# Earlier schedule for the per-block relation sums and their copy-out in the edge-tile pipeline, with new positions for the tiles fetched row by row

A Trainium2 kernel in raw Bass, reviewed for correctness before it was run.

## The reference

~~~python
import numpy as np
import jax
import jax.numpy as jnp
def _softmax(x, axis=-1):
    return jax.nn.softmax(x, axis=axis)
def _gelu(x):
    return jax.nn.gelu(x, approximate=True)
def _silu(x):
    return jax.nn.silu(x)
def _sigmoid(x):
    return jax.nn.sigmoid(x)
def _layernorm(x, axis=-1, eps=1e-05):
    m = jnp.mean(x, axis=axis, keepdims=True)
    v = jnp.var(x, axis=axis, keepdims=True)
    return (x - m) / jnp.sqrt(v + eps)
def _scatter_add(tgt, idx, src, axis=0):
    return tgt.at[idx].add(src)
def _segment_sum(src, seg, n):
    return jax.ops.segment_sum(src, seg, n)
kernel_name = 'mk_gnn_resnorm_d1_gnn_r8_1375a5'
def setup_inputs(seed: int=0):
    np.random.seed(seed)
    _w = jnp.asarray
    def _rec_inputs():
        import jax
        import jax.numpy as jnp
        _gk = jax.random.key(seed)
        x = -0.000202 + 1 * jax.random.normal(jax.random.fold_in(_gk, 1), (6250, 128), jnp.float32)
        _s = jax.random.randint(jax.random.fold_in(_gk, 2), (50000,), 0, 6250, jnp.int32)
        _d = jax.random.randint(jax.random.fold_in(_gk, 3), (50000,), 0, 6250, jnp.int32)
        _loop = jnp.arange(6250, dtype=jnp.int32)
        src = jnp.concatenate([_s, _d, _loop])
        dst = jnp.concatenate([_d, _s, _loop])
        _o = jnp.argsort(dst, stable=True)
        src = src[_o]
        dst = dst[_o]
        edge_type_40 = jax.random.randint(jax.random.fold_in(_gk, 13), (106250,), 0, 40, jnp.int32)
        return (x, src, dst, edge_type_40)
    x, src, dst, edge_type_40 = _rec_inputs()
    def _L0_gnn_setup():
        import jax, jax.numpy as jnp
        import numpy as np
        N, E, D, R = (6250, 200000, 128, 40)
        DIFFUSION_STEPS = 1
        key = jax.random.key(seed)
        ks = jax.random.split(key, 8)
        return {'h': jax.random.normal(ks[0], (N, D), dtype=jnp.float32), 'rFeatures': jax.random.normal(ks[1], (R, D), dtype=jnp.float32), 'relation_weights': jax.random.normal(ks[2], (R, D, D), dtype=jnp.float32) * (1.0 / np.sqrt(D)), 'loop_weight': jax.random.normal(ks[3], (D, D), dtype=jnp.float32) * (1.0 / np.sqrt(D)), 'norm': jax.random.uniform(ks[4], (N, 1), dtype=jnp.float32), 'edge_src': jax.random.randint(ks[5], (E,), 0, N, dtype=jnp.int32), 'edge_dst': jax.random.randint(ks[6], (E,), 0, N, dtype=jnp.int32), 'edge_type': jax.random.randint(ks[7], (E,), 0, R, dtype=jnp.int32)}
    _L0_gnn_all = _L0_gnn_setup()
    _L0_gnn_in = {k: v for k, v in _L0_gnn_all.items() if k in ('rFeatures', 'relation_weights', 'loop_weight')}
    del _L0_gnn_all
    return {'x': x, 'src': src, 'dst': dst, 'edge_type_40': edge_type_40, 'L0_gnn_rFeatures': _L0_gnn_in['rFeatures'], 'L0_gnn_relation_weights': _L0_gnn_in['relation_weights'], 'L0_gnn_loop_weight': _L0_gnn_in['loop_weight']}
def reference(x, src, dst, edge_type_40, L0_gnn_rFeatures, L0_gnn_relation_weights, L0_gnn_loop_weight):
    import jax
    import jax.numpy as jnp
    def _L0_gnn_ref(h, rFeatures, relation_weights, loop_weight, norm, edge_src, edge_dst, edge_type):
        import jax, jax.numpy as jnp
        import numpy as np
        N, E, D, R = (6250, 200000, 128, 40)
        DIFFUSION_STEPS = 1
        n, d = h.shape
        r = relation_weights.shape[0]
        seg = edge_dst.astype(jnp.int32) * r + edge_type.astype(jnp.int32)
        for _ in range(DIFFUSION_STEPS):
            S = jax.ops.segment_sum(h[edge_src], seg, num_segments=n * r).reshape(n, r, d)
            cnt = jax.ops.segment_sum(jnp.ones(edge_src.shape, h.dtype), seg, num_segments=n * r).reshape(n, r)
            agg = jnp.einsum('nrd,rdf->nf', S, relation_weights) + cnt @ rFeatures
            h = agg * norm
        h = jax.nn.relu(h + h @ loop_weight)
        return h
    deg = jnp.maximum(jax.ops.segment_sum(jnp.ones(dst.shape, jnp.float32), dst, num_segments=6250), 1.0)
    deg_isqrt = deg ** (-0.5)
    x = _layernorm(x + _L0_gnn_ref(x, L0_gnn_rFeatures, L0_gnn_relation_weights, L0_gnn_loop_weight, deg_isqrt[:, None], src, dst, edge_type_40), axis=-1)
    return x
_drawn_inputs = setup_inputs
def setup_inputs(seed=0):
    import zlib
    import numpy as np
    out = dict(_drawn_inputs(seed))
    spreads = {}
    factors = {}
    for name, (base, spread) in spreads.items():
        noise = np.random.default_rng([zlib.crc32(name.encode()), seed]).standard_normal(out[name].shape)
        drawn = base * np.exp(spread * noise) if base else spread * noise
        out[name] = jnp.asarray(drawn.astype(out[name].dtype))
    for name, factor in factors.items():
        out[name] = (out[name] * factor).astype(out[name].dtype)
    return out
~~~

## The kernel before

This version passed the check below.

Parts that the change does not touch are left out, as marked.

~~~python
from contextlib import ExitStack
import concourse.bass as bass
from concourse import mybir
ALU = mybir.AluOpType
AX = mybir.AxisListType
F32 = mybir.dt.float32
BF16 = mybir.dt.bfloat16
FP16 = mybir.dt.float16
I32 = mybir.dt.int32
F32R = mybir.dt.float32r
P = 128
N, E, D, R = 6250, 106250, 128, 40
EPS = 1e-05
BANK = 512
BLOCK = P
BLOCKS = -(-N // BLOCK)
LAST_ROWS = N - (BLOCKS - 1) * BLOCK
TPB = 17
TILES = BLOCKS * TPB
FULL = E // P
REST = E - FULL * P
assert TILES * P >= E
WIN = 12
COLS = R + 1
SEGS = 4
SEG = BLOCK + WIN
AHEAD = 7
BEHIND = 5
COLS_T = TILES + TPB
POS = 20
POS_LOAD = 4
ROW_LOAD = 16
ROUND_SHIFT = 10
ROUND_MULT = -(-(1 << ROUND_SHIFT) // SEGS)
assert all(b * ROUND_MULT >> ROUND_SHIFT == b // SEGS for b in range(BLOCKS + 1))
HOTS = 8
HALF = 8
HALVES = [range(0, HALF), range(HALF, TPB)]
BANKS = 6
assert AHEAD >= BANKS and HOTS > AHEAD
PAIR = 2
assert HALF % PAIR == 0
SAFE = 6
SUMS_FROM = 13
SUMS_LATE = 12
LAST_LATE = 8
LAST_SUMS_FROM = 11
LAST_SHARE = 3
DEG_AT = 16
FOLD_RELS = 4
FOLDS = [[R]] + [list(range(r, r + FOLD_RELS)) for r in range(0, R, FOLD_RELS)]
FOLD_TILES = [4 + 2 * g for g in range(len(FOLDS))]
SUM_ORDER = [R] + list(range(R))
LN_STEPS = 9
W_LOAD = 5
W_LOADS = R // W_LOAD + 1
CHECKS = 7
CLEARS = range(0, 1), range(1, 2)
USED = -(-E // P)
RAW = 2 * TPB
GROUPS = -(-TPB // 2)
HIGH_AHEAD = 4
LOW_AHEAD = 3
LAST = BLOCKS - 1
FREE_W = 25
PLAIN_BLOCKS = 5
PLAIN = PLAIN_BLOCKS * TPB
BY_ROW = [i * TPB + TPB // 2 for i in range(7, BLOCKS - 1, 5)] + [-(-E // P) - 1]
BY_ROW_BUFS = 8
X_ROWS = N // P
X_LEFT = N - P * X_ROWS
STAGE = 4
STAGES = X_ROWS // STAGE + 1
assert X_ROWS % STAGE == 0
STAGE_AT = {0: (1, 4, 7, 10, 13, 16), 1: (2, 5, 8, 11, 14)}
STAGED_FIRST = 2
G_NODES = 448
G_CHUNKS = BLOCKS * BLOCK // G_NODES
G_RELS = 4
G_GROUPS = R // G_RELS
G_SETUP = 2
G_STEPS = 3 + R + 3 * G_CHUNKS
assert G_CHUNKS * G_NODES == BLOCKS * BLOCK and G_GROUPS * G_RELS == R
PARTS = 2
assert STAGED_FIRST + sum(len(v) for v in STAGE_AT.values()) == STAGES and PLAIN_BLOCKS >= 4
assert USED > LAST * TPB + SUMS_FROM and R % W_LOAD == 0 and FREE_W % W_LOAD == 0
def bank_of(t):
    return t % BANKS
def build(nc, x, src_main, src_by_tile, src_rest, dst_main, dst_rest, type_main, type_rest, r_features, relation_w, loop_w, out):
    with ExitStack() as ctx:
        x_parts = nc.dram_tensor("x_parts", [N, PARTS * D], F32, kind="Internal").ap()
        def sb(name, shape, dt):
            return ctx.enter_context(nc.sbuf_tensor(name, shape, dt))
        def psum(name, shape, dt=F32):
            return ctx.enter_context(nc.psum_tensor(name, shape, dt))
        def sem(name):
            return ctx.enter_context(nc.semaphore(name))
        w_all = sb("w", [P, COLS * D + 1], F32)
        w = w_all[:, 0:COLS * D].rearrange("p (r d) -> p r d", d=D)
        w_counts = w_all[:, R * D:]
        loop = sb("loop", [P, D], F32)
        ident = sb("ident", [P, P], F32)
        ones = sb("ones", [P, P], F32)
        src = sb("src", [P, COLS_T], I32)
        dst_f = sb("dst_f", [P, COLS_T], F32)
        typ_f = sb("typ_f", [P, COLS_T], F32)
        rel_f = sb("rel_f", [P, COLS_T], F32)
        key_f = sb("key_f", [P, COLS_T], F32)
        pos = sb("pos", [1, BLOCKS * POS], I32)
        iota = sb("iota", [P, R * WIN], FP16)
        ring = sb("ring", [P, COLS, SEGS * SEG], F32)
        def pieces(flat):
            at = 0
            while True:
                cols = yield (flat[:, at - cols:at] if at else None)
                at += cols
                assert at <= flat.shape[1]
        def pieces_in(flat):
            made = pieces(flat)
            next(made)
            return made.send
        piece = pieces_in(w[:, 0:FREE_W, :].rearrange("p r d -> p (r d)"))
        dst, typ = (piece(COLS_T).bitcast(I32) for _ in range(2))
        head, head_next, head_seg, head_off, head_gap, blk_i, rounds, pos_2d = (
            piece(POS)[0:BLOCKS].bitcast(I32) for _ in range(8))
        after = piece(TILES)
        iota_i = piece(R * WIN).bitcast(I32)
        zeros = sb("zeros", [P, COLS, WIN], F32)
        worst = sb("worst", [P, CHECKS], F32)
        broken = sb("broken", [P, CHECKS], F32)
        broken_sum = sb("broken_sum", [1, 1], F32)
        general = sb("general", [1, 4], I32)
        piece = pieces_in(ring[:].rearrange("p r n -> p (r n)"))
        g_agg, g_cnt = piece(BLOCKS * BLOCK), piece(BLOCKS * BLOCK)
        g_rows, g_rows_t, g_msg, g_type = (piece(P) for _ in range(4))
        g_hot, g_mask, g_from = piece(G_NODES), piece(R), piece(G_CHUNKS)
        g_src = sb("g_src", [P, 1], I32)
        raw = sb("raw", [P, RAW, D], F32)
        rows = sb("rows", [P, TPB, PARTS, D], F32R)
        x_in = sb("x_in", [P, 2, STAGE, D], F32)
        x_out = sb("x_out", [P, 2, STAGE, PARTS, D], F32R)
        by_row = x_out.rearrange("p h n c d -> p (h n) c d")
        by_row_src = x_in[0:1].rearrange("o h n d -> o (h n) d").bitcast(I32)
        hot = sb("hot", [P, HOTS, R * WIN], F32R)
        hot_node = sb("hot_node", [P, TPB, WIN], BF16)
        hot_type = sb("hot_type", [P, TPB, P], BF16)
        deg = sb("deg", [P, 1], F32)
        deg_root = sb("deg_root", [P, 1], F32)
        var_eps = sb("var_eps", [P, 1], F32)
        var_root = sb("var_root", [P, 1], F32)
        norm = sb("norm", [P, 1], F32)
        fin_sb = sb("fin_sb", [P, D + 1], F32)
        h_sb = sb("h_sb", [P, D], F32)
        x_blk = sb("x_blk", [P, D], F32)
        y_sb = sb("y_sb", [P, D], F32)
        y_sum = sb("y_sum", [P, 1], F32)
        y_mid = sb("y_mid", [P, D], F32)
        rstd = sb("rstd", [P, 1], F32)
        out_sb = sb("out_sb", [P, D], F32)
        banks = [psum(f"win_ps{b}", [P, BANK]) for b in range(BANKS)]
        win_ps = [b[:, 0:COLS * WIN].rearrange("p (r n) -> p r n", n=WIN) for b in banks]
        agg_ps = [psum(f"agg_ps{h}", [P, BANK]) for h in range(2)]
        def sums_of(c):
            return agg_ps[c % 2][:, 0:D + 1]
        last_count_ps = banks[0][0:LAST_ROWS, 0:1]
        g_prod_ps = banks[5]
        g_turn_ps, g_agg_ps, g_cnt_ps = (
            banks[b][:, 0:n] for b, n in ((2, P), (3, G_NODES), (4, G_NODES)))
# ... lines 169 to 208 left out
        gather_issued = sem("gather_issued")
        by_row_src_loaded = [sem(f"by_row_src_loaded{j}") for j in range(len(BY_ROW))]
        by_row_landed = [sem(f"by_row_landed{j}") for j in range(len(BY_ROW))]
        gathered = [sem(f"gathered{k}") for k in range(TPB)]
        types_ready = sem("types_ready")
# ... lines 214 to 231 left out
        def known(i, low):
            return not isinstance(i, int) or i >= low
        def known_less(i, high):
            return not isinstance(i, int) or i < high
        def seg_start(eng, block):
# ... lines 237 to 244 left out
        def tiles_of(i):
            return min(TPB, USED - i * TPB) if isinstance(i, int) else TPB
        def gathers_into(k, t):
            return len([n for n in range(k, t + 1, TPB) if n not in BY_ROW])
        def rows_in_tile(t):
            return min(P, E - t * P)
        def group_of(t):
            return t // TPB * GROUPS + t % TPB // 2
        def pair_ahead(i, k, by):
            j = k // 2 + by
            return (i, j) if j < GROUPS else (i + 1, j - GROUPS)
        def stage_rows(n):
            if n == STAGES - 1:
# ... lines 258 to 271 left out
        def window(eng, regs, i, k):
            if k % POS_LOAD == 0:
                n = min(POS_LOAD, TPB - k)
                at = i * POS + k
                eng.load(regs[k:k + n], pos[0:1, at:at + n] if isinstance(i, int) else pos[0:1, bass.ds(at, n)])
            return eng.snap(regs[k], min_val=0, max_val=SEGS * SEG - WIN)
        def path(eng, in_order, in_general):
# ... lines 279 to 291 left out
        def column(t):
            return slice(t, t + 1) if isinstance(t, int) else bass.ds(t, 1)
        def nodes(c):
            return slice(c * BLOCK, (c + 1) * BLOCK) if isinstance(c, int) else bass.ds(c * BLOCK, BLOCK)
        def g_finish(eng, step):
            step(3, False, False, False, True)
            with eng.Fori(4, BLOCKS + 1) as i:
                step(i, False, False, False, True)
            for i in range(BLOCKS + 1, BLOCKS + 3):
                step(i, False, False, False, True)
        block = ctx.enter_context(nc.Block())
        @block.sync
        def _(sp):
# ... lines 305 to 312 left out
            def stage_load(n):
                p, rows_each, of, _ = stage_rows(n)
                to = x_in[0:p, n % 2, 0:rows_each]
                sp.dma_start(to if rows_each > 1 else to.rearrange("p n d -> p (n d)"), of).then_inc(stage_loaded[n % 2], 16)
            def stage_store(n):
                p, rows_each, _, to = stage_rows(n)
                of = x_out[0:p, n % 2, 0:rows_each].bitcast(F32)
                sp.wait_ge(stage_low, n + 1)
                sp.dma_start(to, of.rearrange("p n c d -> p n (c d)") if rows_each > 1 else of.rearrange(
                    "p n c d -> p (n c d)")).then_inc(staged[n % 2], 16)
            for n in range(STAGED_FIRST):
# ... lines 324 to 337 left out
            def in_order():
# ... lines 339 to 346 left out
                index = [sp.alloc_register(f"sp_row{n}") for n in range(ROW_LOAD)]
                for j, t in enumerate(BY_ROW):
                    sp.wait_ge(by_row_src_loaded[j], 16)
                    if j >= BY_ROW_BUFS:
                        sp.wait_ge(tile_done, BY_ROW[j - BY_ROW_BUFS] + 1)
                    for p in range(rows_in_tile(t)):
                        if p % ROW_LOAD == 0:
# ... lines 354 to 356 left out
                        sp.dma_start(by_row[p:p + 1, j % BY_ROW_BUFS].rearrange("p c d -> p (c d)").bitcast(F32),
                                     x_parts[bass.ds(row, 1), :]).then_inc(by_row_landed[j], 16)
                    if j + BY_ROW_BUFS < len(BY_ROW):
                        load_by_row_src(j + BY_ROW_BUFS)
            def load_by_row_src(j):
                t = BY_ROW[j]
                of = src_by_tile[t:t + 1, :] if t < FULL else src_rest.rearrange("p o -> o p")
                sp.dma_start(by_row_src[0:1, j % BY_ROW_BUFS, 0:rows_in_tile(t)], of).then_inc(
                    by_row_src_loaded[j], 16)
# ... lines 366 to 371 left out
        def _(pool):
# ... lines 373 to 379 left out
            nc.gpsimd.memset(ones[:], 1.0)
            nc.gpsimd.memset(ident[:], 0.0).then_inc(const_done, 1)
            nc.gpsimd.iota(iota_i, pattern=[[1, R * WIN]], base=0, channel_multiplier=0)
            nc.gpsimd.iota(blk_i, pattern=[[0, POS]], base=0, channel_multiplier=1).then_inc(iota_done, 1)
            pool.wait_ge(const_done, 1)
            nc.gpsimd.affine_select(out=ident[:], in_=ident[:], compare_op=ALU.not_equal, fill=1.0, base=0,
                                    pattern=[[-1, P]], channel_multiplier=1).then_inc(const_done, 1)
            def gather(t):
                if t in BY_ROW:
                    return
                k = t % TPB
                at_least(pool, gathered[k], gathers_into(k, t - 1) * 16)
                n = rows_in_tile(t)
                if t >= PLAIN:
                    if t == PLAIN:
                        for h in range(2):
                            pool.wait_ge(staged[h], len(range(h, STAGES, 2)) * 16)
                    pool.wait_ge(tile_done, t - TPB + 1)
                    pool.indirect_dma_start(
                        rows[0:n, k].rearrange("p c d -> p (c d)").bitcast(F32), None, x_parts,
                        bass.IndirectOffsetOnAxis(ap=src[0:n, t:t + 1], axis=0), engine_sem=gather_issued).then_inc(
                            gathered[k], 16)
                    return
                if t >= RAW:
                    pool.wait_ge(low_done, group_of(t - RAW) + 1)
                pool.indirect_dma_start(
                    raw[:, t % RAW], None, x, bass.IndirectOffsetOnAxis(ap=src[:, t:t + 1], axis=0),
                    engine_sem=gather_issued).then_inc(gathered[k], 16)
            pool.wait_ge(first_src_loaded, 16)
            for t in range(TPB):
                gather(t)
            def in_order():
                pool.wait_ge(src_loaded, 2 * 16)
                for t in range(TPB, USED):
                    gather(t)
            def g_gather():
                pool.indirect_dma_start(g_rows, None, x, bass.IndirectOffsetOnAxis(ap=g_src[:], axis=0)).then_inc(
                    g_gathered, 16)
            def in_general():
                for k in range(TPB):
                    pool.wait_ge(gathered[k], 16)
                pool.wait_ge(g_step, G_SETUP)
                pool.wait_ge(g_idx, 16)
                g_gather()
                want, then = (pool.alloc_register(f"g_want{n}") for n in range(2))
                pool.reg_mov(then, 2 * 16)
                with pool.Fori(1, TILES):
                    pool.reg_mov(want, then)
                    pool.wait_ge(g_idx, want)
                    pool.reg_add(then, want, 16)
                    g_gather()
            path(pool, in_order, in_general)
        @block.scalar
        def _(act):
            act.wait_ge(padded, 2)
            for t, skip in ((head, 0), (head_next, 1)):
                whole_blocks, more = divmod(FULL - skip, TPB)
                act.dma_start(t[0:whole_blocks, 0:TPB], dst_main[0, skip:skip + whole_blocks * TPB].rearrange(
                    "(b k) -> b k", k=TPB)).then_inc(heads_loaded, 16)
                act.dma_start(t[whole_blocks:whole_blocks + 1, 0:more], dst_main[
                    0:1, skip + whole_blocks * TPB:FULL]).then_inc(heads_loaded, 16)
                act.dma_start(t[whole_blocks:whole_blocks + 1, more:more + 1], dst_rest[0:1, :]).then_inc(heads_loaded, 16)
            act.wait_ge(zeros_done, 1)
            clear_ring(nc.scalar.copy, CLEARS[1])
            def stage_high_part(n):
                act.wait_ge(stage_loaded[n % 2], (n // 2 + 1) * 16)
                if n >= 2:
                    act.wait_ge(staged[n % 2], n // 2 * 16)
                p, rows_each, _, _ = stage_rows(n)
                nc.scalar.copy(x_out[0:p, n % 2, 0:rows_each, 0], x_in[0:p, n % 2, 0:rows_each]).then_inc(stage_high, 1)
            def high(i, j):
                at, whole = pair_rows(i, j)
                for k in range(at.start, at.stop):
                    act.wait_ge(gathered[k], (i + 1) * 16)
                nc.scalar.copy(rows[:, at, 0], whole).then_inc(high_done, 1)
            regs = [act.alloc_register(f"act_pos{k}") for k in range(TPB)]
            def step(i, tiles, sums, late, fin):
                if tiles and isinstance(i, int):
                    act.wait_ge(pos_ready, 16)
                for k in range(TPB):
                    if tiles and k < tiles_of(i):
                        t = i * TPB + k
                        if k % 2 == 0:
                            ahead, j = pair_ahead(i, k, HIGH_AHEAD)
                            if isinstance(ahead, int) and ahead < PLAIN_BLOCKS:
                                high(ahead, j)
                        if k == 0:
                            if isinstance(i, int) and i == 0:
                                act.wait_ge(ring_zero, len(CLEARS))
                            if known(i, 1):
                                act.wait_ge(cleared, i)
                        if isinstance(i, int) and k in STAGE_AT.get(i, ()):
                            stage_high_part(stage_of(i, k))
                        start = window(act, regs, i, k)
                        act.wait_ge(tile_done, t + 1)
                        at_least(act, copied, t)
                        nc.scalar.copy(ring[:, :, bass.ds(start + 1, WIN - 1)],
                                       win_ps[bank_of(t)][:, :, 1:WIN]).then_inc(copied, 1)
                    if tiles and isinstance(i, int) and i * TPB + k - 1 in FOLD_TILES:
                        copy_folded(FOLD_TILES.index(i * TPB + k - 1))
                    if late and k == (SUMS_LATE if known_less(i, LAST) else LAST_LATE):
                        copy_fin(i - 2, sums_of(i - 2))
                    if fin:
                        c = i - 3
                        if k == 5:
                            act.wait_ge(ln, c * LN_STEPS + 1)
                            nc.scalar.sqrt(deg_root[:], deg[:]).then_inc(rooted, 1)
                        if k == 10 and known_less(i, BLOCKS + 2):
                            act.wait_ge(ln, c * LN_STEPS + 4)
                            nxt = x[(c + 1) * P:min((c + 2) * P, N), :] if isinstance(c, int) else x[
                                bass.ds((c + 1) * P, P), :]
                            act.dma_start(x_blk[0:nxt.shape[0], :], nxt).then_inc(x_blk_loaded, 16)
                        if k == 12:
                            act.wait_ge(ln, c * LN_STEPS + 7)
                            nc.scalar.sqrt(var_root[:], var_eps[:]).then_inc(rooted, 1)
                        if k == 16:
                            act.wait_ge(ln, (c + 1) * LN_STEPS)
                            to = out[c * P:min((c + 1) * P, N), :] if isinstance(c, int) else out[bass.ds(c * P, P), :]
                            act.dma_start(to, out_sb[0:to.shape[0], :]).then_inc(stored, 16)
            def copy_folded(g):
                act.wait_ge(fold_done, g + 1)
                nc.scalar.copy(fold_cols(g), fold_ps(g)).then_inc(w_folded, 1)
            def copy_fin(c, ps):
                act.wait_ge(sums_done, c + 1)
                at_least(act, ln, (c - 1) * LN_STEPS + 3)
                nc.scalar.copy(fin_sb[:], ps).then_inc(fin_copied, 1)
            def g_turn(t):
                act.wait_ge(g_turned, t + 1)
                nc.scalar.copy(g_rows_t, g_turn_ps).then_inc(g_copied, 1)
            def g_finish_step(i, tiles, sums, late, fin):
                c = i - 3
                copy_fin(c, g_sums_ps)
                step(i, tiles, sums, late, fin)
            def in_general():
                for g in range(len(FOLDS)):
                    copy_folded(g)
                g_tiles(g_turn)(act)
                g_finish(act, g_finish_step)
            def root_of_degree(c):
                act.wait_ge(ln, c * LN_STEPS + 1)
                nc.scalar.sqrt(deg_root[:], deg[:]).then_inc(rooted, 1)
            def next_x(c):
                n = min(P, N - (c + 1) * P)
                act.wait_ge(ln, c * LN_STEPS + 4)
                act.dma_start(x_blk[0:n, :], x[(c + 1) * P:(c + 1) * P + n, :]).then_inc(x_blk_loaded, 16)
            def root_and_store(c):
                n = min(P, N - c * P)
                act.wait_ge(ln, c * LN_STEPS + 7)
                nc.scalar.sqrt(var_root[:], var_eps[:]).then_inc(rooted, 1)
                act.wait_ge(ln, (c + 1) * LN_STEPS)
                act.dma_start(out[c * P:c * P + n, :], out_sb[0:n, :]).then_inc(stored, 16)
            def drain():
                root_of_degree(LAST - 2)
                next_x(LAST - 2)
                root_and_store(LAST - 2)
                copy_fin(LAST - 1, sums_of(LAST - 1))
                root_of_degree(LAST - 1)
                next_x(LAST - 1)
                root_and_store(LAST - 1)
                root_of_degree(LAST)
                root_and_store(LAST)
            def in_order():
                for n in range(STAGED_FIRST):
                    stage_high_part(n)
                for j in range(HIGH_AHEAD):
                    high(0, j)
                run(act, step)
                drain()
            path(act, in_order, in_general)
            act.wait_ge(stored, BLOCKS * 16)
        @block.vector
        def _(dve):
            done = [0]
            def chain(ins):
                done[0] += 1
                ins.then_inc(meta, 1)
                dve.wait_ge(meta, done[0])
            nc.vector.memset(zeros[:], 0.0).then_inc(zeros_done, 1)
            nc.vector.memset(hot_type[:, :, R:], 0.0).then_inc(types_padded, 1)
            dve.wait_ge(iota_done, 1)
            nc.vector.tensor_copy(iota[:], iota_i)
            dve.wait_ge(zeros_done, 1)
            clear_ring(nc.vector.tensor_copy, CLEARS[0])
            dve.wait_ge(edges_loaded, 4 * 16)
            nc.vector.tensor_copy(typ_f[:], typ)
            chain(nc.vector.tensor_copy(dst_f[:], dst))
            dve.wait_ge(lo_spread, 1)
            half = COLS_T // 2
            for b in range(2):
                c = slice(b * half, (b + 1) * half)
                ins = nc.vector.tensor_tensor(rel_f[:, c], dst_f[:, c], lo_ps[b][:, 0:half], ALU.subtract)
            chain(ins)
            chain(nc.vector.scalar_tensor_tensor(out=key_f[:], in0=typ_f[:], scalar=float(WIN), in1=rel_f[:],
                                                 op0=ALU.mult, op1=ALU.add))
            first = half - 1
            nc.vector.tensor_tensor(after[:, 0:first], dst_f[:, 0:first], lo_ps[0][:, 1:half], ALU.subtract)
            chain(nc.vector.tensor_tensor(after[:, first:TILES], dst_f[:, first:TILES],
                                          lo_ps[1][:, 0:TILES - first], ALU.subtract))
            chain(nc.vector.memset(worst[:], 0.0))
            nc.vector.tensor_reduce(worst[:, 0:1], rel_f[:, 0:TILES], AX.X, ALU.min)
            nc.vector.tensor_reduce(worst[:, 1:2], after, AX.X, ALU.max)
# ... lines 581 to 584 left out
            chain(nc.vector.tensor_tensor(head_gap[:, tiles], head_next[:, tiles], head[:, tiles], ALU.subtract))
            nc.vector.tensor_reduce(worst[0:BLOCKS, 2:3], head_gap[:, tiles], AX.X, ALU.max)
            nc.vector.tensor_copy(worst[0:1, 3:4], head[0:1, 0:1])
            chain(nc.vector.tensor_tensor(rounds[:, tiles], head_seg[:, tiles], blk_i[:, tiles], ALU.subtract))
            nc.vector.tensor_reduce(worst[0:BLOCKS, 4:5], rounds[:, tiles], AX.X, ALU.max)
            nc.vector.tensor_reduce(worst[0:BLOCKS, 5:6], rounds[:, tiles], AX.X, ALU.min)
            chain(nc.vector.tensor_reduce(worst[0:BLOCKS, 6:7], rounds[:, SAFE:TPB], AX.X, ALU.min))
            for n, (op, limit) in enumerate(((ALU.is_lt, 0), (ALU.is_gt, 0), (ALU.is_gt, WIN - 1), (ALU.is_gt, WIN - 1),
                                             (ALU.is_gt, 1), (ALU.is_lt, -1), (ALU.is_lt, 0))):
# ... lines 594 to 621 left out
            def one_hot_types(i, h):
                ks, t = HALVES[h], i * TPB + HALVES[h][0]
                n = len(ks)
                ts = slice(t, t + n) if isinstance(t, int) else bass.ds(t, n)
                at = slice(ks[0], ks[0] + n)
                nc.vector.tensor_tensor(
# ... lines 628 to 632 left out
            def finish(c, k, ps=fin_sb, degree=fin_sb[:, D:D + 1], n=P):
                if k == 4:
                    if ps is fin_sb:
                        dve.wait_ge(fin_copied, c + 1)
                    else:
                        dve.wait_ge(last_counted, 1)
                    nc.vector.tensor_scalar(deg[0:n], degree[0:n], 1.0, None, ALU.max).then_inc(ln, 1)
# ... lines 640 to 668 left out
            def merge(i, tiles):
                dve.wait_ge(added, i * TPB + SAFE if tiles else USED)
                if not tiles:
                    dve.wait_ge(copied, USED)
# ... lines 673 to 676 left out
            def clear(i):
# ... lines 678 to 682 left out
                nc.vector.tensor_copy(ring[:, :, bass.ds(old + BLOCK, WIN)], zeros[:]).then_inc(cleared, 1)
            def step(i, tiles, sums, late, fin):
                c = i - 3
                for k in range(TPB):
                    if sums and known(i, 2) and k == SAFE:
                        merge(i, tiles)
                    if tiles and k < tiles_of(i):
                        t = i * TPB + k
                        if k % 2 == 0:
                            ahead, j = pair_ahead(i, k, LOW_AHEAD)
                            if isinstance(ahead, int) and ahead < PLAIN_BLOCKS:
                                low(ahead, j)
                        if k == 4:
                            one_hot_types(i, 1)
                        if k == 14 and known_less(i, LAST):
                            clear(i)
                        if k == 13 and known_less(i, LAST):
                            one_hot_types(i + 1, 0)
                        if isinstance(i, int) and k in STAGE_AT.get(i, ()):
                            stage_low_part(stage_of(i, k))
                        start = window(dve, regs, i, k)
                        dve.wait_ge(copied, t + 1)
                        at_least(dve, added, t)
                        if k == 0 and known(i, 1):
                            dve.wait_ge(cleared, i)
                        a = ring[:, :, bass.ds(start, 1)]
                        last = min(t + BEHIND, USED - 1)
                        dve.wait_ge(gather_issued, last + 1 - len([n for n in BY_ROW if n <= last]))
                        nc.vector.tensor_tensor(a, a, win_ps[bank_of(t)][:, :, 0:1], ALU.add).then_inc(added, 1)
                        if known_less(t + AHEAD, USED):
                            one_hot(t + AHEAD, (t + AHEAD) % HOTS)
                    if fin:
                        finish(c, k)
            def drain():
                merge(LAST + 1, False)
                for c in range(LAST - 2, LAST):
                    for k in range(TPB):
                        finish(c, k)
                for k in range(TPB):
                    finish(LAST, k, sums_of(LAST), last_count_ps, LAST_ROWS)
            def in_order():
                one_hot_types(0, 0)
# ... lines 725 to 734 left out
            def g_tile(t):
# ... lines 736 to 744 left out
                for r in range(R):
# ... lines 746 to 748 left out
                    if r == 0:
                        then(nc.vector.tensor_scalar(g_msg, product, g_mask[:, 0:1], None, ALU.mult))
                    else:
                        then(nc.vector.scalar_tensor_tensor(out=g_msg, in0=product, scalar=g_mask[:, r:r + 1], in1=g_msg,
                                                            op0=ALU.mult, op1=ALU.add))
# ... lines 754 to 771 left out
        def _(pe):
# ... lines 773 to 782 left out
            def tile(i, k):
                t = i * TPB + k
                if k % PAIR == 0:
# ... lines 786 to 790 left out
                    for n in pair:
                        nc.tensor.matmul(banks[bank_of(n)][:, R * WIN:COLS * WIN], hot_type[:, n % TPB],
                                         hot_node[:, n % TPB], start=True, stop=True)
                if not known_less(i, PLAIN_BLOCKS) or not isinstance(i, int):
                    if t in BY_ROW:
                        pe.wait_ge(by_row_landed[BY_ROW.index(t)], rows_in_tile(t) * 16)
                    else:
                        pe.wait_ge(gathered[k], gathers_into(k, t) * 16)
                elif k % 2 == 0:
                    pe.wait_ge(low_done, i * GROUPS + k // 2 + 1)
                of = by_row[:, BY_ROW.index(t) % BY_ROW_BUFS] if t in BY_ROW else rows[:, k]
                for part in range(PARTS):
                    ins = nc.tensor.matmul(banks[bank_of(t)][:, 0:R * WIN], of[:, part], hot[:, t % HOTS],
                                           start=False, stop=(part == PARTS - 1), skip_group_check=True)
                if k % 2 == 1 or k == tiles_of(i) - 1:
                    ins.then_inc(tile_done, 2 if k % 2 == 1 else 1)
            slots = TPB - SUMS_FROM + SUMS_LATE
            late_from = COLS * (TPB - SUMS_FROM) // slots
            def relations(rs, c):
                seg = seg_start(pe, c)
                for n in rs:
                    r = SUM_ORDER[n]
                    ins = nc.tensor.matmul(sums_of(c)[:, 0:D + 1 if r == R else D], ring[:, r, bass.ds(seg, BLOCK)],
                                           w_counts if r == R else w[:, r, :], start=(n == 0), stop=(n == COLS - 1))
                if COLS - 1 in rs:
                    ins.then_inc(sums_done, 1)
            def slot(n):
                return range(COLS * n // slots, COLS * (n + 1) // slots)
            def late_slot(n):
                left = COLS - late_from
                return range(late_from + left * n // LAST_LATE, late_from + left * (n + 1) // LAST_LATE)
            def fold(g):
                if g == 0:
# ... lines 824 to 828 left out
                ins.then_inc(fold_done, 1)
            def step(i, tiles, sums, late, fin):
                for k in range(TPB):
                    if tiles and k < tiles_of(i):
                        tile(i, k)
                    if tiles and isinstance(i, int) and i * TPB + k in FOLD_TILES:
                        fold(FOLD_TILES.index(i * TPB + k))
                    if known_less(i, LAST):
                        if late and k < SUMS_LATE:
                            relations(slot(TPB - SUMS_FROM + k), i - 2)
                        if sums and k == SUMS_FROM:
                            sums_from(i)
                        if sums and k >= SUMS_FROM:
                            relations(slot(k - SUMS_FROM), i - 1)
                    elif tiles:
                        if k < LAST_LATE:
                            relations(late_slot(k), i - 2)
                        if k == LAST_SUMS_FROM:
                            sums_from(i)
                        if LAST_SUMS_FROM <= k < tiles_of(i):
                            at = (k - LAST_SUMS_FROM) * LAST_SHARE
                            relations(range(at, at + LAST_SHARE), i - 1)
            def sums_from(i):
                if known(i, 2):
                    pe.wait_ge(merged, i - 1)
                else:
                    pe.wait_ge(added, i * TPB + SAFE)
                    pe.wait_ge(w_folded, len(FOLDS))
                at_least(pe, fin_copied, i - 2)
            def drain():
                done = (tiles_of(LAST) - LAST_SUMS_FROM) * LAST_SHARE
                relations(range(done, COLS), LAST - 1)
                seg = seg_start(pe, LAST)
                pe.wait_ge(merged, LAST)
                pe.wait_ge(fin_copied, LAST - 1)
                for n, r in enumerate(SUM_ORDER):
                    if n == DEG_AT:
                        nc.tensor.matmul(last_count_ps, ring[:, R, seg:seg + LAST_ROWS], ones[:, 0:1], start=True,
                                         stop=True).then_inc(last_counted, 1)
                    ins = nc.tensor.matmul(sums_of(LAST)[0:LAST_ROWS, 0:D], ring[:, r, seg:seg + LAST_ROWS], w[:, r, :],
                                           start=(n == 0), stop=(n == COLS - 1))
                ins.then_inc(sums_done, 1)
# ... lines 871 to 887 left out
            def in_general():
# ... lines 889 to 892 left out
                pe.wait_ge(g_step, G_SETUP + TILES * G_STEPS)
                for c in range(BLOCKS):
                    g_sums(c)
            def in_order():
# ... lines 897 to 899 left out
def run(eng, step):
    for i in range(BLOCKS):
        step(i, True, i >= 1, i >= 2, i >= 3)
_OUT = (N, D)
def kernel(x, src, dst, edge_type_40, L0_gnn_rFeatures, L0_gnn_relation_weights, L0_gnn_loop_weight):
# ... lines 905 to 918 left out
    args = [nc.dram_tensor(k, a.shape, mybir.dt.from_np(a.dtype), kind="ExternalInput").ap() for k, a in arrays.items()]
    out = nc.dram_tensor("out", _OUT, F32, kind="ExternalOutput").ap()
# ... lines 921 to 924 left out
~~~

## The change

The change starts each block's 41 relation matmuls at tile 9 of the next trip instead of tile 13, and ends them at tile 7 of the trip after it instead of tile 11. The work is still spread over 16 slots. The copy of the finished sums to `fin_sb` moves forward with it. The last trip gets its own faster split so that less remains for the drain, and the tiles that the sync engine fetches row by row are moved to later blocks with closer spacing near the end.

~~~diff
--- before.py
+++ after.py
@@ -40,14 +40,15 @@
 assert AHEAD >= BANKS and HOTS > AHEAD
 PAIR = 2
 assert HALF % PAIR == 0
 SAFE = 6
-SUMS_FROM = 13
-SUMS_LATE = 12
-LAST_LATE = 8
-LAST_SUMS_FROM = 11
-LAST_SHARE = 3
+SUMS_FROM = 9
+SUMS_LATE = 8
+LAST_LATE = 6
+LAST_SUMS_FROM = 8
+LAST_SHARE = 4
 DEG_AT = 16
+FIN_LAST_TILE = 9
 FOLD_RELS = 4
 FOLDS = [[R]] + [list(range(r, r + FOLD_RELS)) for r in range(0, R, FOLD_RELS)]
 FOLD_TILES = [4 + 2 * g for g in range(len(FOLDS))]
 SUM_ORDER = [R] + list(range(R))
@@ -64,9 +65,9 @@
 LAST = BLOCKS - 1
 FREE_W = 25
 PLAIN_BLOCKS = 5
 PLAIN = PLAIN_BLOCKS * TPB
-BY_ROW = [i * TPB + TPB // 2 for i in range(7, BLOCKS - 1, 5)] + [-(-E // P) - 1]
+BY_ROW = [i * TPB + TPB // 2 for i in (9, 14, 19, 24, 29, 34, 39, 43, 47)] + [-(-E // P) - 1]
 BY_ROW_BUFS = 8
 X_ROWS = N // P
 X_LEFT = N - P * X_ROWS
 STAGE = 4
@@ -476,9 +477,9 @@
                         nc.scalar.copy(ring[:, :, bass.ds(start + 1, WIN - 1)],
                                        win_ps[bank_of(t)][:, :, 1:WIN]).then_inc(copied, 1)
                     if tiles and isinstance(i, int) and i * TPB + k - 1 in FOLD_TILES:
                         copy_folded(FOLD_TILES.index(i * TPB + k - 1))
-                    if late and k == (SUMS_LATE if known_less(i, LAST) else LAST_LATE):
+                    if late and k == (SUMS_LATE if known_less(i, LAST) else FIN_LAST_TILE):
                         copy_fin(i - 2, sums_of(i - 2))
                     if fin:
                         c = i - 3
                         if k == 5:
~~~

## The check

The check is the build for the chip, then a run in the instruction-level simulator with its race detector on. The run must end, and the outputs must be finite and agree with the reference within bounds. The ways it can end:

A. it passes
B. a data race: two accesses to the same memory (SBUF, PSUM or DRAM) that nothing orders, a PSUM bank conflict among them
C. a semaphore race: a wait that different increments can meet, or an increment or clear that is not ordered with a wait and can change what the wait sees
D. deadlock or hang: instructions wait on each other for ever, whether the build finds the cycle, the simulator stops, or the run times out
E. NaN or inf turns up in an output or on the way
F. wrong values: finite, but they differ from the reference by more than the check allows
G. a read of memory that was never written or still holds another tile's data, or an access out of bounds
H. the build refuses the kernel: no space, an operand or instruction that the hardware rules do not allow, or a check of the builder such as low-precision accumulation
I. the chip stops the program with an error

## The review, before the run

Some helper bodies are not shown (`merge`, `clear`, `finish`, `one_hot`, `fold_ps`). Where one matters, its visible waits and its earlier use are relied on.

**Slot arithmetic.** `slots` = 17−9+8 = 16 and `late_from` = 41·8//16 = 20.
- Tiles 9..16 issue `slot(0..7)`, which is 0..19. Tiles 0..7 of the next trip issue `slot(8..15)`, which is 20..40.
- In trip 48, `late_slot(0..5)` covers 20..40 with `left` = 21.
- `LAST_SHARE` 4 over tiles 8..14 gives 0..27. The drain computes `done` = (15−8)·4 = 28 and issues 28..40.
- Each block gets one start, one stop and one `sums_done`. The order of accumulation is unchanged.

**Ring segments.** PE now reads segment i−1 from tile 9.
- `sums_from` waits `merged, i - 1`. `merge` follows `dve.wait_ge(added, i * TPB + SAFE ...)`, and each add follows `copied`. Tiles 0..5 are therefore ordered before the read.
- Later tiles start in block i or beyond, which the `rounds[:, SAFE:TPB]` check guards.
- For i=1 the wait is `added` ≥ 23, and 9 is still past `SAFE` = 6.
- Reads of a segment end four tiles earlier than before, so the clear at tile 14 gains room.

**Weights at the first sum.** `FOLD_TILES` ends at tile 24, which is trip 1, k=7. ACT copies the last fold after tile 25, which needs `tile_done` ≥ 26. PE's tile 26 (k=9) raises it to 27 before `sums_from(1)` waits for `w_folded` = 11. The margin is narrow but there is no cycle.

**PSUM.** Blocks alternate between `agg_ps[0]` and `agg_ps[1]`. Block i−1 reuses the bank of block i−3. `at_least(pe, fin_copied, i - 2)` covers that reuse, since block i−3 is copied at trip i−1, k=8. In the drain, block 48 waits `fin_copied` ≥ 47, which the trip-48 copy at k=9 meets.

**Place deserving the least trust: `copy_fin` at k=8.**
- ACT has copied tile (i,8) and then waits `sums_done` ≥ i−1 and `ln` ≥ (i−3)·9+3.
- PE meets the first at (i,7).
- DVE must reach the third `finish` step by k ≤ 8, because its k=9 add waits for a copy that ACT has not yet issued. That body is not shown.
- The old code already made this same wait at k=8 in trip 48 (`LAST_LATE` = 8), with `finish(45, k)` running in that trip. The third step must therefore lie at k ≤ 8.
- That old trip-48 wait also exercised the bound of 3 as protection for `fin_sb`, without the later k=10 wait on step 4.
- Trips 3 and 4 add `low`: at k=8 DVE needs pair 7, which ACT's `high` made at k=6.
- `one_hot` at k=8 reuses the slot of tile 7, already counted in `tile_done`.
- `gather_issued` at k=8 needs the gather of tile 13, which depends only on the previous trip.

**PE stall at k=9.** DVE needs only tiles up to (i,5) to merge. All their inputs precede PE's wait.

**Last trip.** At k=8 `tile_done` stands at 816+8, because k=8 adds nothing. The merge needs 816+6. `fin_copied` ≥ 46 comes from trip 47. ACT's wait at k=9 needs sums from PE (48,5) and `ln` from DVE k ≤ 8. Both are reachable.

**`BY_ROW`.**
- There are still ten sorted entries, first 161 and last 830. The semaphore lists follow its length.
- `gathers_into` and the `gather_issued` subtraction are computed from the list.
- Buffers 0 and 1 are reused for j=8 and j=9 after `tile_done` ≥ 162 and 247.
- All positions lie past the plain and staging blocks.
- Tile 830 has 10 real rows. It reuses buffer 1, already fully written, so stale rows are finite.

**Others.** Shapes, dtypes and memory sizes are unchanged. The assert `USED > LAST * TPB + SUMS_FROM` holds (831 > 825). The general path passes `late=False` and never evaluates the new constants there.

Chances: A 92%, B 2%, C 1%, D 3%, E 0.3%, F 0.7%, G 0.4%, H 0.4%, I 0.2%.

Forecast: A

## The result

The version passed the check.

## An earlier try

An earlier version of this change deadlocked:

~~~text
DeadlockException: Deadlock detected!
simulate(): machine quiescent with 41 timeline(s) still parked — deadlock:
  core 0 I-22585: parked on SemWait { wait: SyncWait { sync_type: semaphore, id: 184, ant_name: Some("ln"), wait_mode: sem_ge_imm, wait_value: Some(408), wait_reg: None }, receive_overhead_ns: 8 }
  core 0 I-22587: parked on DeviceAcquire { device: Engine { engine: Activation, component: WAIT_STAGE }, role: OTHER, parts: DeviceParts { mask: 65535, mode: 0 } }
  core 0 I-33740: parked on SemWait { wait: SyncWait { sync_type: semaphore, id: 176, ant_name: Some("copied"), wait_mode: sem_ge_imm, wait_value: Some(824), wait_reg: None }, receive_overhead_ns: 11 }
  core 0 I-40995: parked on DeviceAcquire { device: Engine { engine: PE, component: WAIT_STAGE }, role: OTHER, parts: DeviceParts { mask: 65535, mode: 0 } }
  core 0 I-40995: parked on SemWait { wait: SyncWait { sync_type: semaphore, id: 177, ant_name: Some("added"), wait_mode: sem_ge_imm, wait_value: Some(824), wait_reg: None }, receive_overhead_ns: 29 }
  core 0 I-40996: parked on DeviceAcquire { device: Engine { engine: PE, component: WAIT_STAGE }, role: OTHER, parts: DeviceParts { mask: 65535, mode: 0 } }
[cut]
~~~

From that version to this one:

~~~diff
--- before.py
+++ after.py
@@ -41,18 +41,19 @@
 PAIR = 2
 assert HALF % PAIR == 0
 SAFE = 6
 SUMS_FROM = 9
 SUMS_LATE = 8
 LAST_LATE = 6
 LAST_SUMS_FROM = 8
 LAST_SHARE = 4
 DEG_AT = 16
+FIN_LAST_TILE = 9
 FOLD_RELS = 4
 FOLDS = [[R]] + [list(range(r, r + FOLD_RELS)) for r in range(0, R, FOLD_RELS)]
 FOLD_TILES = [4 + 2 * g for g in range(len(FOLDS))]
 SUM_ORDER = [R] + list(range(R))
 LN_STEPS = 9
 W_LOAD = 5
 W_LOADS = R // W_LOAD + 1
 CHECKS = 7
 CLEARS = range(0, 1), range(1, 2)
@@ -471,19 +472,19 @@
                         if isinstance(i, int) and k in STAGE_AT.get(i, ()):
                             stage_high_part(stage_of(i, k))
                         start = window(act, regs, i, k)
                         act.wait_ge(tile_done, t + 1)
                         at_least(act, copied, t)
                         nc.scalar.copy(ring[:, :, bass.ds(start + 1, WIN - 1)],
                                        win_ps[bank_of(t)][:, :, 1:WIN]).then_inc(copied, 1)
                     if tiles and isinstance(i, int) and i * TPB + k - 1 in FOLD_TILES:
                         copy_folded(FOLD_TILES.index(i * TPB + k - 1))
-                    if late and k == (SUMS_LATE if known_less(i, LAST) else LAST_LATE):
+                    if late and k == (SUMS_LATE if known_less(i, LAST) else FIN_LAST_TILE):
                         copy_fin(i - 2, sums_of(i - 2))
                     if fin:
                         c = i - 3
                         if k == 5:
                             act.wait_ge(ln, c * LN_STEPS + 1)
                             nc.scalar.sqrt(deg_root[:], deg[:]).then_inc(rooted, 1)
                         if k == 10 and known_less(i, BLOCKS + 2):
                             act.wait_ge(ln, c * LN_STEPS + 4)
                             nxt = x[(c + 1) * P:min((c + 2) * P, N), :] if isinstance(c, int) else x[
~~~

## Which parts matter

Each of these was run through the same check:

- the change without its part at lines 68 to 68 (from `BY_ROW = [i * TPB + TPB // 2 for i in range(7, BLOCKS - 1, 5)] + [-(-E`) of the kernel before: passed the check
- the change without its part at lines 480 to 480 (from `if late and k == (SUMS_LATE if known_less(i, LAST) else LAST_LATE):`) of the kernel before: deadlocked ("DeadlockException: Deadlock detected! / simulate(): machine quiescent with 41 timeline(s) still parked — deadlock: /   core 0 I-22585: parked on SemWait { wait: SyncWait { sync_type: semaphore, id: 184, ant_name: Some("ln"), wait_mode: sem_ge_imm, wait_value: Some(408), wait_reg: None }, receive_overhead_ns: 8 }")

## Why

**The copy-out in the last trip decides.** In trip 48 ACT copies a tile to the ring, raising `copied`. In the same `k` it may then run `copy_fin(46)`, which waits `at_least(act, ln, (c - 1) * LN_STEPS + 3)`, that is 45·9+3 = 408. DVE, in each `k` that has a tile, waits `dve.wait_ge(copied, t + 1)`, then adds, then runs `finish(45, k)`, whose steps raise `ln`.

The earlier try put `copy_fin(46)` at `LAST_LATE` = 6.
- ACT's code order was: copy tile 822 (48·17+6, `copied` = 823), `copy_fin(46)`, copy tile 823.
- DVE's order was: add 822, `finish(45, 6)`, wait `copied` ≥ 824, add 823, `finish(45, 7)`.
- The tool shows both ends, `ln` at 408 and `copied` at 824. Neither line names an engine. By the code the `ln` wait is ACT's, and the `copied` wait is DVE's, since ACT is already parked on `ln` and PE on `added`.

DVE had therefore run `finish(45, 6)` without reaching 408. The increment lay behind a wait that only ACT's next copy could meet, and that copy lay behind ACT's wait for `ln`. The PE entry, `added` ≥ 824, waits for the add of that same tile 823 and is a consequence. Tile 829 has the same bank as 823, which fits such a wait.

The run with line 480 restored deadlocked with the same `ln` value of 408, so that line is needed.

**The step is bracketed.** The hang puts the third `ln` step of a block after `k` = 6. The version before waited for the same 408 at `k` = 8 in trip 48 and passed, so the step is at 7 or 8. `FIN_LAST_TILE = 9` and `SUMS_LATE = 8` are both late enough: ACT has by then issued every copy that DVE needs to get there.

**PE's share is a separate clock.** `late_slot(n)` ends at `k` = 5 in the last trip, so `sums_done` ≥ 47 was reachable even for the copy at 6. PE finishing early did not make the copy safe early, because `copy_fin` also depends on DVE's pace. The fix separates the two positions: `LAST_LATE` still splits PE's work, and `FIN_LAST_TILE` places ACT's copy.

**First sum, trip 1.** `sums_from(1)` waits `pe.wait_ge(w_folded, len(FOLDS))`.
- The last fold tile is 24 (trip 1, `k` = 7), and ACT copies that fold after tile 25.
- Tile 25 needs `tile_done` ≥ 26. PE raises the count only on odd `k` or a trip's last tile, so it goes from 25 at `k` = 7 to 27 at `k` = 9.
- `tile(i, k)` precedes `sums_from(i)`, so `SUMS_FROM` = 9 holds.
- `SUMS_FROM` = 8 would put PE's wait before the increment ACT needs, and would hang by the code (not run).

**PSUM and `fin_sb`.** `sums_of(c)` alternates two banks.
- `at_least(pe, fin_copied, i - 2)` holds block i−1 until block i−3 is copied, at `k` = 8 of trip i−1. The drain's `pe.wait_ge(fin_copied, LAST - 1)` covers block 48.
- The bound of three `ln` steps protects `fin_sb`. The earlier kernel's last trip already relied on it at `k` = 8, ahead of the step-4 wait at `k` = 10, and passed the race detector.

**Work coverage.** Twenty relations from tile 9, then 21 in tiles 0..7, make 41. In the last trip 28 run in tiles 8..14 and the drain does 28..40.

**`BY_ROW`.** The run without it also passed, so the other changes do not depend on the new positions.

**Not settled:** which of `k` = 7 or 8 holds the third step; whether `FIN_LAST_TILE` = 8 would pass here (not run, though the bracket suggests it); and whether the schedule is faster.

## On a chip

The wait orders argued here are counts in each engine's own stream, so they do not depend on instruction times; that rests on the code. The Trainium skill's page "PSUM — Partial Sum Buffer" says two engines in one bank and quadrant at once raise an error and corrupt data on the chip, so the handovers of `agg_ps` rest on `sums_done` and `fin_copied` there too. No chip run is shown, so speed and the results on silicon stay open.

## The review in hindsight

The forecast was right, and it picked the right place to distrust: `copy_fin`. The deciding step was to set ACT's wait against DVE's next wait: "its k=9 add waits for a copy that ACT has not yet issued". It then bounded the unknown step from the version known to pass: "The third step must therefore lie at k ≤ 8." That inference carries both new positions, 8 in ordinary trips and 9 in the last, and the runs agree with it.

It also saw that the old last trip relied on the bound of three `ln` steps alone, which closes the question about `fin_sb`.

Two points stayed short, neither harmful to the forecast. It did not ask why line 480 needs its own constant: with `LAST_LATE` now 6, the old expression would have put the copy outside the range its argument had shown safe. It also called the `w_folded` margin "narrow" without saying how narrow; the `tile_done` steps of 25 and 27 show that one tile earlier gives a cycle.

## What to carry to other kernels

When a wait is moved earlier in an engine's stream, list everything it waits for and check that each producer can reach its increment with only what the waiting engine has issued by then. A constant that places work on one engine should not silently place a wait on another: here the sums were ready, but the `ln` steps were not. A position that a passing version already used bounds a producer from above in trips where that producer runs the same steps and its other waits can also be met by then, and a deadlock report with exact wait values can bound it from below.
